# Rework of the state-space stage: half-size Toeplitz operand on 64-row array tiles, tanh-based gate, double-buffered u and gate tiles, and a matching new layout in expand, scan and contract

A Trainium2 kernel in Tile, reviewed for correctness before it was run.

## The reference

~~~python
import numpy as np
import jax
import jax.numpy as jnp
def _softmax(x, axis=-1):
    return jax.nn.softmax(x, axis=axis)
def _gelu(x):
    return jax.nn.gelu(x, approximate=True)
def _silu(x):
    return jax.nn.silu(x)
def _sigmoid(x):
    return jax.nn.sigmoid(x)
def _layernorm(x, axis=-1, eps=1e-5):
    m = jnp.mean(x, axis=axis, keepdims=True)
    v = jnp.var(x, axis=axis, keepdims=True)
    return (x - m) / jnp.sqrt(v + eps)
def _scatter_add(tgt, idx, src, axis=0):
    return tgt.at[idx].add(src)
def _segment_sum(src, seg, n):
    return jax.ops.segment_sum(src, seg, n)
kernel_name = 'mk_metaformer_d2_conv_nhwc96_ecd697'
def setup_inputs(seed: int = 0):
    np.random.seed(seed)
    _w = jnp.asarray
    def _rec_inputs():
        import jax
        import jax.numpy as jnp
        _gk = jax.random.key(seed)
        x = 7.572e-06 + 1 * jax.random.normal(jax.random.fold_in(_gk, 1), (32, 56, 56, 96), jnp.float32)
        return x
    x = _rec_inputs()
    def _L0_conv_setup():
        import jax, jax.numpy as jnp
        import numpy as np
        WS = 7
        HEADS = 3
        HD = 32
        HIDDEN = 96
        DISP = WS // 2
        NEG_INF = float('-inf')
        def _relative_indices():
            idx = np.array([[i, j] for i in range(WS) for j in range(WS)])
            rel = idx[None, :, :] - idx[:, None, :] + WS - 1
            return rel.astype(np.int32)
        def _upper_lower_mask():
            m = np.zeros((WS * WS, WS * WS), dtype=np.float32)
            m[-DISP * WS:, :-DISP * WS] = NEG_INF
            m[:-DISP * WS, -DISP * WS:] = NEG_INF
            return m
        key = jax.random.key(seed)
        ks = jax.random.split(key, 6)
        B, H, W = (32, 56, 56)
        inner = HEADS * HD
        return {'x': jax.random.normal(ks[0], (B, H, W, HIDDEN), jnp.float32), 'w_qkv': jax.random.normal(ks[1], (HIDDEN, inner * 3), jnp.float32) * 0.05, 'b_qkv': jax.random.normal(ks[2], (inner * 3,), jnp.float32) * 0.05, 'pos_embedding': jax.random.normal(ks[3], (2 * WS - 1, 2 * WS - 1), jnp.float32), 'w_out': jax.random.normal(ks[4], (inner, HIDDEN), jnp.float32) * 0.05, 'b_out': jax.random.normal(ks[5], (HIDDEN,), jnp.float32) * 0.05}
    _L0_conv_all = _L0_conv_setup()
    _L0_conv_in = {k: v for k, v in _L0_conv_all.items() if k in ('w_qkv', 'b_qkv', 'pos_embedding', 'w_out', 'b_out', )}
    del _L0_conv_all
    def _L0_ffn_setup():
        import jax, jax.numpy as jnp
        import numpy as np
        def _float_quantize(x, exp_bits, man_bits):
            bias = 2 ** (exp_bits - 1) - 1
            _, e = jnp.frexp(x)
            e = e - 1
            e = jnp.maximum(e, 1 - bias)
            scale = jnp.exp2((e - man_bits).astype(x.dtype))
            q = jnp.round(x / scale) * scale
            max_val = jnp.asarray((2.0 - 2.0 ** (-man_bits)) * 2.0 ** bias, x.dtype)
            q = jnp.where(jnp.abs(q) > max_val, jnp.sign(q) * jnp.inf, q)
            return jnp.where(x == 0, jnp.zeros_like(x), q)
        EXP_MUL, MAN_MUL = (5, 2)
        EXP_ACC, MAN_ACC = (5, 10)
        q_mul = lambda x: _float_quantize(x, EXP_MUL, MAN_MUL)
        q_acc = lambda x: _float_quantize(x, EXP_ACC, MAN_ACC)
        def _qlinear(x, W, b):
            y = q_acc(jnp.einsum('bsk,nk->bsn', q_mul(x), q_mul(W)))
            return q_acc(y + q_mul(b))
        key = jax.random.key(seed)
        ks = jax.random.split(key, 5)
        n_embd, hidden = (96, 4 * 96)
        B, S = (16, 4096)
        s_in = 1.0 / np.sqrt(n_embd)
        s_h = 1.0 / np.sqrt(hidden)
        return {'x': jax.random.normal(ks[0], (B, S, n_embd), jnp.float32), 'W1': jax.random.normal(ks[1], (hidden, n_embd), jnp.float32) * s_in, 'b1': jax.random.normal(ks[2], (hidden,), jnp.float32) * s_in, 'W2': jax.random.normal(ks[3], (n_embd, hidden), jnp.float32) * s_h, 'b2': jax.random.normal(ks[4], (n_embd,), jnp.float32) * s_h}
    _L0_ffn_all = _L0_ffn_setup()
    _L0_ffn_in = {k: v for k, v in _L0_ffn_all.items() if k in ('W1', 'b1', 'W2', 'b2', )}
    del _L0_ffn_all
    def _L1_conv_setup():
        import jax, jax.numpy as jnp
        import numpy as np
        CH = 96
        E = 2 * CH
        S = 16
        LN_EPS = 0.001
        def _layernorm(x, gamma, beta):
            mean = jnp.mean(x, axis=-1, keepdims=True)
            var = jnp.mean(jnp.square(x - mean), axis=-1, keepdims=True)
            return (x - mean) / jnp.sqrt(var + LN_EPS) * gamma + beta
        def _ssm_scan(u, A, B, C, D):
            Bn, H, W, Ech = u.shape
            u_t = jnp.moveaxis(u, 2, 0)
            def step(state, u_w):
                st = state * A + u_w[..., None] * B
                y = jnp.sum(st * C, axis=-1) + S * u_w * D
                return (st, y)
            init = jnp.zeros((Bn, H, Ech, S), dtype=u.dtype)
            _, y = jax.lax.scan(step, init, u_t)
            return jnp.moveaxis(y, 0, 2)
        key = jax.random.key(seed)
        ks = jax.random.split(key, 8)
        inputs = jax.random.normal(ks[0], (8, 128, 128, CH), dtype=jnp.float32)
        scale = 0.05
        return {'inputs': inputs, 'ln_gamma': jnp.ones((CH,), jnp.float32), 'ln_beta': jnp.zeros((CH,), jnp.float32), 'W_expand': jax.random.normal(ks[1], (CH, E), jnp.float32) * scale, 'W_gate': jax.random.normal(ks[2], (CH, E), jnp.float32) * scale, 'A': jax.random.normal(ks[3], (E, S), jnp.float32) * scale, 'B': jax.random.normal(ks[4], (E, S), jnp.float32) * scale, 'C': jax.random.normal(ks[5], (E, S), jnp.float32) * scale, 'D': jnp.zeros((E,), jnp.float32), 'W_out': jax.random.normal(ks[6], (E, CH), jnp.float32) * scale}
    _L1_conv_all = _L1_conv_setup()
    _L1_conv_in = {k: v for k, v in _L1_conv_all.items() if k in ('ln_gamma', 'ln_beta', 'W_expand', 'W_gate', 'A', 'B', 'C', 'D', 'W_out', )}
    del _L1_conv_all
    def _L1_ffn_setup():
        import jax, jax.numpy as jnp
        import numpy as np
        def _float_quantize(x, exp_bits, man_bits):
            bias = 2 ** (exp_bits - 1) - 1
            _, e = jnp.frexp(x)
            e = e - 1
            e = jnp.maximum(e, 1 - bias)
            scale = jnp.exp2((e - man_bits).astype(x.dtype))
            q = jnp.round(x / scale) * scale
            max_val = jnp.asarray((2.0 - 2.0 ** (-man_bits)) * 2.0 ** bias, x.dtype)
            q = jnp.where(jnp.abs(q) > max_val, jnp.sign(q) * jnp.inf, q)
            return jnp.where(x == 0, jnp.zeros_like(x), q)
        EXP_MUL, MAN_MUL = (5, 2)
        EXP_ACC, MAN_ACC = (5, 10)
        q_mul = lambda x: _float_quantize(x, EXP_MUL, MAN_MUL)
        q_acc = lambda x: _float_quantize(x, EXP_ACC, MAN_ACC)
        def _qlinear(x, W, b):
            y = q_acc(jnp.einsum('bsk,nk->bsn', q_mul(x), q_mul(W)))
            return q_acc(y + q_mul(b))
        key = jax.random.key(seed)
        ks = jax.random.split(key, 5)
        n_embd, hidden = (96, 4 * 96)
        B, S = (16, 4096)
        s_in = 1.0 / np.sqrt(n_embd)
        s_h = 1.0 / np.sqrt(hidden)
        return {'x': jax.random.normal(ks[0], (B, S, n_embd), jnp.float32), 'W1': jax.random.normal(ks[1], (hidden, n_embd), jnp.float32) * s_in, 'b1': jax.random.normal(ks[2], (hidden,), jnp.float32) * s_in, 'W2': jax.random.normal(ks[3], (n_embd, hidden), jnp.float32) * s_h, 'b2': jax.random.normal(ks[4], (n_embd,), jnp.float32) * s_h}
    _L1_ffn_all = _L1_ffn_setup()
    _L1_ffn_in = {k: v for k, v in _L1_ffn_all.items() if k in ('W1', 'b1', 'W2', 'b2', )}
    del _L1_ffn_all
    return {
        "x": x,
        "L0_conv_w_qkv": _L0_conv_in["w_qkv"],
        "L0_conv_b_qkv": _L0_conv_in["b_qkv"],
        "L0_conv_pos_embedding": _L0_conv_in["pos_embedding"],
        "L0_conv_w_out": _L0_conv_in["w_out"],
        "L0_conv_b_out": _L0_conv_in["b_out"],
        "L0_ffn_W1": _L0_ffn_in["W1"],
        "L0_ffn_b1": _L0_ffn_in["b1"],
        "L0_ffn_W2": _L0_ffn_in["W2"],
        "L0_ffn_b2": _L0_ffn_in["b2"],
        "L1_conv_ln_gamma": _L1_conv_in["ln_gamma"],
        "L1_conv_ln_beta": _L1_conv_in["ln_beta"],
        "L1_conv_W_expand": _L1_conv_in["W_expand"],
        "L1_conv_W_gate": _L1_conv_in["W_gate"],
        "L1_conv_A": _L1_conv_in["A"],
        "L1_conv_B": _L1_conv_in["B"],
        "L1_conv_C": _L1_conv_in["C"],
        "L1_conv_D": _L1_conv_in["D"],
        "L1_conv_W_out": _L1_conv_in["W_out"],
        "L1_ffn_W1": _L1_ffn_in["W1"],
        "L1_ffn_b1": _L1_ffn_in["b1"],
        "L1_ffn_W2": _L1_ffn_in["W2"],
        "L1_ffn_b2": _L1_ffn_in["b2"],
    }
def reference(x, L0_conv_w_qkv, L0_conv_b_qkv, L0_conv_pos_embedding, L0_conv_w_out, L0_conv_b_out, L0_ffn_W1, L0_ffn_b1, L0_ffn_W2, L0_ffn_b2, L1_conv_ln_gamma, L1_conv_ln_beta, L1_conv_W_expand, L1_conv_W_gate, L1_conv_A, L1_conv_B, L1_conv_C, L1_conv_D, L1_conv_W_out, L1_ffn_W1, L1_ffn_b1, L1_ffn_W2, L1_ffn_b2):
    import jax
    import jax.numpy as jnp
    def _L0_conv_ref(x, w_qkv, b_qkv, pos_embedding, w_out, b_out):
        import jax, jax.numpy as jnp
        import numpy as np
        WS = 7
        HEADS = 3
        HD = 32
        HIDDEN = 96
        DISP = WS // 2
        NEG_INF = float('-inf')
        def _relative_indices():
            idx = np.array([[i, j] for i in range(WS) for j in range(WS)])
            rel = idx[None, :, :] - idx[:, None, :] + WS - 1
            return rel.astype(np.int32)
        def _upper_lower_mask():
            m = np.zeros((WS * WS, WS * WS), dtype=np.float32)
            m[-DISP * WS:, :-DISP * WS] = NEG_INF
            m[:-DISP * WS, -DISP * WS:] = NEG_INF
            return m
        B, H, W, _ = x.shape
        nw_h, nw_w = (H // WS, W // WS)
        nw = nw_h * nw_w
        scale = HIDDEN ** (-0.5)
        rel = jnp.asarray(_relative_indices())
        ul_mask = jnp.asarray(_upper_lower_mask())
        xs = jnp.roll(x, (-DISP, -DISP), axis=(1, 2))
        qkv = xs @ w_qkv + b_qkv
        q, k, v = jnp.split(qkv, 3, axis=-1)
        def to_windows(e):
            e = e.reshape(B, nw_h, WS, nw_w, WS, HEADS, HD)
            e = e.transpose(0, 5, 1, 3, 2, 4, 6)
            return e.reshape(B, HEADS, nw, WS * WS, HD)
        q, k, v = (to_windows(q), to_windows(k), to_windows(v))
        att = jnp.einsum('bhwid,bhwjd->bhwij', q, k) * scale
        att = att + pos_embedding[rel[:, :, 0], rel[:, :, 1]]
        att = att.at[:, :, -nw_w:].add(ul_mask)
        att = jax.nn.softmax(att, axis=-1)
        out = jnp.einsum('bhwij,bhwjd->bhwid', att, v)
        out = out.reshape(B, HEADS, nw_h, nw_w, WS, WS, HD)
        out = out.transpose(0, 2, 4, 3, 5, 1, 6).reshape(B, H, W, HEADS * HD)
        out = out @ w_out + b_out
        out = jnp.roll(out, (DISP, DISP), axis=(1, 2))
        return out
    def _L0_ffn_ref(x, W1, b1, W2, b2):
        import jax, jax.numpy as jnp
        import numpy as np
        def _float_quantize(x, exp_bits, man_bits):
            bias = 2 ** (exp_bits - 1) - 1
            _, e = jnp.frexp(x)
            e = e - 1
            e = jnp.maximum(e, 1 - bias)
            scale = jnp.exp2((e - man_bits).astype(x.dtype))
            q = jnp.round(x / scale) * scale
            max_val = jnp.asarray((2.0 - 2.0 ** (-man_bits)) * 2.0 ** bias, x.dtype)
            q = jnp.where(jnp.abs(q) > max_val, jnp.sign(q) * jnp.inf, q)
            return jnp.where(x == 0, jnp.zeros_like(x), q)
        EXP_MUL, MAN_MUL = (5, 2)
        EXP_ACC, MAN_ACC = (5, 10)
        q_mul = lambda x: _float_quantize(x, EXP_MUL, MAN_MUL)
        q_acc = lambda x: _float_quantize(x, EXP_ACC, MAN_ACC)
        def _qlinear(x, W, b):
            y = q_acc(jnp.einsum('bsk,nk->bsn', q_mul(x), q_mul(W)))
            return q_acc(y + q_mul(b))
        h = jax.nn.relu(_qlinear(x, W1, b1))
        y = _qlinear(h, W2, b2)
        return y
    def _L1_conv_ref(inputs, ln_gamma, ln_beta, W_expand, W_gate, A, B, C, D, W_out):
        import jax, jax.numpy as jnp
        import numpy as np
        CH = 96
        E = 2 * CH
        S = 16
        LN_EPS = 0.001
        def _layernorm(x, gamma, beta):
            mean = jnp.mean(x, axis=-1, keepdims=True)
            var = jnp.mean(jnp.square(x - mean), axis=-1, keepdims=True)
            return (x - mean) / jnp.sqrt(var + LN_EPS) * gamma + beta
        def _ssm_scan(u, A, B, C, D):
            Bn, H, W, Ech = u.shape
            u_t = jnp.moveaxis(u, 2, 0)
            def step(state, u_w):
                st = state * A + u_w[..., None] * B
                y = jnp.sum(st * C, axis=-1) + S * u_w * D
                return (st, y)
            init = jnp.zeros((Bn, H, Ech, S), dtype=u.dtype)
            _, y = jax.lax.scan(step, init, u_t)
            return jnp.moveaxis(y, 0, 2)
        x = _layernorm(inputs, ln_gamma, ln_beta)
        x_proj = jnp.einsum('bhwc,ce->bhwe', x, W_expand)
        gate = jax.nn.sigmoid(jnp.einsum('bhwc,ce->bhwe', x, W_gate))
        ssm_out = _ssm_scan(x_proj, A, B, C, D)
        gated = gate * ssm_out
        return jnp.einsum('bhwe,ec->bhwc', gated, W_out)
    def _L1_ffn_ref(x, W1, b1, W2, b2):
        import jax, jax.numpy as jnp
        import numpy as np
        def _float_quantize(x, exp_bits, man_bits):
            bias = 2 ** (exp_bits - 1) - 1
            _, e = jnp.frexp(x)
            e = e - 1
            e = jnp.maximum(e, 1 - bias)
            scale = jnp.exp2((e - man_bits).astype(x.dtype))
            q = jnp.round(x / scale) * scale
            max_val = jnp.asarray((2.0 - 2.0 ** (-man_bits)) * 2.0 ** bias, x.dtype)
            q = jnp.where(jnp.abs(q) > max_val, jnp.sign(q) * jnp.inf, q)
            return jnp.where(x == 0, jnp.zeros_like(x), q)
        EXP_MUL, MAN_MUL = (5, 2)
        EXP_ACC, MAN_ACC = (5, 10)
        q_mul = lambda x: _float_quantize(x, EXP_MUL, MAN_MUL)
        q_acc = lambda x: _float_quantize(x, EXP_ACC, MAN_ACC)
        def _qlinear(x, W, b):
            y = q_acc(jnp.einsum('bsk,nk->bsn', q_mul(x), q_mul(W)))
            return q_acc(y + q_mul(b))
        h = jax.nn.relu(_qlinear(x, W1, b1))
        y = _qlinear(h, W2, b2)
        return y
    def _gn(v, G=32, eps=1e-5):
        B_, H_, W_, C_ = v.shape
        g = v.reshape(B_, H_, W_, G, C_ // G)
        m = jnp.mean(g, axis=(1, 2, 4), keepdims=True)
        s = jnp.var(g, axis=(1, 2, 4), keepdims=True)
        return ((g - m) / jnp.sqrt(s + eps)).reshape(v.shape)
    def _ln_c(v, eps=1e-6):
        m = jnp.mean(v, axis=-1, keepdims=True)
        s = jnp.var(v, axis=-1, keepdims=True)
        return (v - m) / jnp.sqrt(s + eps)
    def _ln_t(v, eps=1e-5):
        m = jnp.mean(v, axis=-1, keepdims=True)
        s = jnp.var(v, axis=-1, keepdims=True)
        return (v - m) / jnp.sqrt(s + eps)
    def _to_tokens(v):
        B_, H_, W_, C_ = v.shape
        return v.reshape(B_, H_ * W_, C_)
    def _from_tokens(t, like):
        return t.reshape(like.shape)
    x = x + _L0_conv_ref(_ln_c(x), L0_conv_w_qkv, L0_conv_b_qkv, L0_conv_pos_embedding, L0_conv_w_out, L0_conv_b_out)
    t = _to_tokens(x)
    t = t + _L0_ffn_ref(_ln_t(t), L0_ffn_W1, L0_ffn_b1, L0_ffn_W2, L0_ffn_b2)
    x = _from_tokens(t, x)
    x = x + _L1_conv_ref(_ln_c(x), L1_conv_ln_gamma, L1_conv_ln_beta, L1_conv_W_expand, L1_conv_W_gate, L1_conv_A, L1_conv_B, L1_conv_C, L1_conv_D, L1_conv_W_out)
    t = _to_tokens(x)
    t = t + _L1_ffn_ref(_ln_t(t), L1_ffn_W1, L1_ffn_b1, L1_ffn_W2, L1_ffn_b2)
    x = _from_tokens(t, x)
    return x
~~~

## The kernel before

This version passed the check below.

~~~python
from contextlib import ExitStack
import concourse.bass as bass
import concourse.tile as tile
from concourse import mybir
from concourse.masks import make_identity
from concourse._compat import with_exitstack
F32 = mybir.dt.float32
F16 = mybir.dt.float16
F8 = mybir.dt.float8e5
AF = mybir.ActivationFunctionType
ALU = mybir.AluOpType
AX = mybir.AxisListType
C = 96
HW = 56
WS = 7
SH = 3
NH = 3
HD = 32
HID = 4 * C
E = 2 * C
NS = 16
TP = 2 * HW
G = 7
NBLK = 4
NRP = NBLK * G
NTOK = G * TP
NWB = 16
NPAIR = NWB // 2
W2 = WS * WS
OVER = 64 - W2
HALF = NPAIR * W2
PADW = HW + SH
SPLITS = ((0, 4), (4, 7))
MASKED = -1.0e30
LNC_EPS = 1e-6
LNT_EPS = 1e-5
SSM_EPS = 1e-3
@with_exitstack
def kernel_body(
    ctx: ExitStack,
    tc: tile.TileContext,
    x: bass.AP,
    w_qkv: bass.AP,
    b_qkv: bass.AP,
    pos: bass.AP,
    w_out: bass.AP,
    b_out: bass.AP,
    f0_w1: bass.AP,
    f0_b1: bass.AP,
    f0_w2: bass.AP,
    f0_b2: bass.AP,
    gamma: bass.AP,
    beta: bass.AP,
    w_expand: bass.AP,
    w_gate: bass.AP,
    ssm_a: bass.AP,
    ssm_b: bass.AP,
    ssm_c: bass.AP,
    ssm_d: bass.AP,
    ssm_w_out: bass.AP,
    f1_w1: bass.AP,
    f1_b1: bass.AP,
    f1_w2: bass.AP,
    f1_b2: bass.AP,
    out: bass.AP,
):
    nc = tc.nc
    nimg = x.shape[0]
    nblocks = nimg * NBLK
    const = ctx.enter_context(tc.tile_pool(name="const", bufs=1))
    xpool = ctx.enter_context(tc.tile_pool(name="xpool", bufs=6))
    work = ctx.enter_context(tc.tile_pool(name="work", bufs=1))
    two = ctx.enter_context(tc.tile_pool(name="two", bufs=2))
    three = ctx.enter_context(tc.tile_pool(name="three", bufs=3))
    psum = ctx.enter_context(tc.tile_pool(name="psum", bufs=8, space=bass.MemoryType.PSUM))
    dram = ctx.enter_context(tc.tile_pool(name="dram", bufs=1, space=bass.MemoryType.DRAM))
    def bank(name):
        return psum.tile([128, 512], F32, tag="ps", name=name)
    def block_dmas(img, blk):
        def rows(t, h, n):
            return t[img, h : h + 2 * n].rearrange("(g r) w c -> (r w) g c", r=2)
        def row(t, h):
            return t[img, h]
        h0 = 2 * G * blk + SH
        if h0 + 2 * G <= HW:
            return [(slice(0, TP), slice(0, G), lambda t: rows(t, h0, G))]
        n = (HW - h0) // 2
        wrapped = (h0 + 2 * n + 2) % HW
        return [
            (slice(0, TP), slice(0, n), lambda t: rows(t, h0, n)),
            (slice(0, HW), n, lambda t: row(t, HW - 1)),
            (slice(HW, TP), n, lambda t: row(t, 0)),
            (slice(0, TP), slice(n + 1, G), lambda t: rows(t, wrapped, G - n - 1)),
        ]
    xtiles = {}
    def load(i):
        if i >= nblocks:
            return
        xb = xpool.tile([TP, G, C], F32, tag="xb", name=f"xb_{i}")
        for parts, pairs, src in block_dmas(i // NBLK, i % NBLK):
            nc.sync.dma_start(xb[parts, pairs, :], src(x))
        xtiles[i] = xb
    def store(i):
        xb = xtiles.pop(i)
        for parts, pairs, dst in block_dmas(i // NBLK, i % NBLK):
            nc.sync.dma_start(dst(out), xb[parts, pairs, :])
    load(0)
    ident = const.tile([128, 128], F32, name="ident")
    make_identity(nc, ident)
    neg_half = const.tile([TP, G], F32, name="neg_half")
    nc.gpsimd.memset(neg_half, -0.5)
    wqkv = const.tile([C + 1, 3 * C], F32, name="wqkv")
    nc.scalar.dma_start(wqkv[0:C, :], w_qkv)
    nc.scalar.dma_start(wqkv[C : C + 1, :], b_qkv[None, :])
    wo = const.tile([C + 1, C], F32, name="wo")
    nc.scalar.dma_start(wo[0:C, :], w_out)
    nc.scalar.dma_start(wo[C : C + 1, :], b_out[None, :])
    ffns = []
    for n, (w1, b1, w2, b2) in enumerate(((f0_w1, f0_b1, f0_w2, f0_b2), (f1_w1, f1_b1, f1_w2, f1_b2))):
        w1s = three.tile([128, 3, C], F32, tag="tmp", name=f"w1s_{n}")
        nc.scalar.dma_start(w1s, w1.rearrange("(h p) c -> p h c", p=128))
        pt = bank(f"w1t_{n}")
        for h in range(3):
            nc.tensor.transpose(pt[0:C, h * 128 : (h + 1) * 128], w1s[:, h, :], ident)
        w1q = const.tile([C, HID], F8, name=f"w1q_{n}")
        nc.vector.tensor_copy(w1q, pt[0:C, 0:HID], saturate=False)
        w2s = three.tile([C, HID], F32, tag="tmp", name=f"w2s_{n}")
        nc.scalar.dma_start(w2s, w2)
        pt = bank(f"w2t_{n}")
        for h in range(3):
            nc.tensor.transpose(pt[:, h * C : (h + 1) * C], w2s[:, h * 128 : (h + 1) * 128], ident[0:C, 0:C])
        w2q = const.tile([128, 3, C], F8, name=f"w2q_{n}")
        nc.vector.tensor_copy(w2q, pt[:, 0 : 3 * C].rearrange("p (h c) -> p h c", h=3), saturate=False)
        b1s = const.tile([128, 3], F32, name=f"b1s_{n}")
        nc.scalar.dma_start(b1s, b1.rearrange("(h p) -> p h", p=128))
        b1e = const.tile([128, 3], F8, name=f"b1e_{n}")
        nc.vector.tensor_copy(b1e, b1s, saturate=False)
        b1q = const.tile([128, 3], F32, name=f"b1q_{n}")
        nc.vector.tensor_copy(b1q, b1e)
        b2s = three.tile([TP, C], F32, tag="tmp", name=f"b2s_{n}")
        nc.scalar.dma_start(b2s, b2[None, :].to_broadcast([TP, C]))
        b2e = const.tile([TP, C], F8, name=f"b2e_{n}")
        nc.vector.tensor_copy(b2e, b2s, saturate=False)
        b2q = const.tile([TP, C], F16, name=f"b2q_{n}")
        nc.vector.tensor_copy(b2q, b2e)
        ffns.append((w1q, b1q, w2q, b2q))
    gam = const.tile([C, 1], F32, name="gam")
    nc.scalar.dma_start(gam, gamma[:, None])
    bet = const.tile([C, 1], F32, name="bet")
    nc.scalar.dma_start(bet, beta[:, None])
    weg = const.tile([C, 2 * E], F32, name="weg")
    nc.scalar.dma_start(weg[:, 0:E], w_expand)
    nc.scalar.dma_start(weg[:, E : 2 * E], w_gate)
    wso = const.tile([C, 2, C], F32, name="wso")
    nc.scalar.dma_start(wso, ssm_w_out.rearrange("(h p) c -> p h c", p=C))
    bias1 = const.tile([128, W2], F32, name="bias1")
    nc.vector.memset(bias1, 0.0)
    for iy in range(WS):
        for ix in range(WS):
            for par in range(2):
                p = par * 64 + iy * WS + ix
                eng = nc.scalar if par else nc.sync
                eng.dma_start(
                    bias1[p : p + 1, :].rearrange("p (a b) -> p a b", a=WS),
                    pos[None, WS - 1 - iy : 2 * WS - 1 - iy, WS - 1 - ix : 2 * WS - 1 - ix],
                )
    bias = const.tile([128, NPAIR, W2], F32, name="bias")
    nc.vector.tensor_copy(bias, bias1[:, None, :].to_broadcast([128, NPAIR, W2]))
    cut = (WS - SH) * WS
    mask = const.tile([128, W2], F32, name="mask")
    nc.vector.memset(mask, 0.0)
    nc.vector.memset(mask[:, cut:W2], MASKED)
    low = const.tile([128, W2], F32, name="low")
    nc.vector.memset(low, 0.0)
    nc.vector.memset(low[:, 0:cut], MASKED)
    for par in range(2):
        half = mask[par * 64 : par * 64 + 64, :]
        nc.gpsimd.affine_select(
            out=half, in_=half, pattern=[[0, W2]], compare_op=ALU.is_ge, fill=0.0, base=cut - 1, channel_multiplier=-1
        )
        half = low[par * 64 : par * 64 + 64, :]
        nc.gpsimd.affine_select(
            out=half, in_=half, pattern=[[0, W2]], compare_op=ALU.is_ge, fill=0.0, base=-cut, channel_multiplier=1
        )
    nc.vector.tensor_add(mask, mask, low)
    bias_last = const.tile([128, NPAIR, W2], F32, name="bias_last")
    nc.vector.tensor_copy(bias_last, bias)
    nc.vector.tensor_tensor(
        bias_last[:, NPAIR // 2 :, :],
        bias[:, NPAIR // 2 :, :],
        mask[:, None, :].to_broadcast([128, NPAIR // 2, W2]),
        ALU.add,
    )
    abc = three.tile([C, 3, 2, NS], F32, tag="tmp", name="ssm_abc")
    for n, src in enumerate((ssm_a, ssm_b, ssm_c)):
        nc.scalar.dma_start(abc[:, n], src.rearrange("(h p) s -> p h s", p=C))
    a_t, b_t, c_t = abc[:, 0], abc[:, 1], abc[:, 2]
    d_t = const.tile([C, 2], F32, name="ssm_d")
    nc.scalar.dma_start(d_t, ssm_d.rearrange("(h p) -> p h", p=C))
    powers = work.tile([C, 2, HW, NS], F32, tag="u", name="powers")
    nc.gpsimd.tensor_copy(powers[:, :, 0, :], b_t)
    for t in range(1, HW):
        nc.gpsimd.tensor_tensor(powers[:, :, t, :], powers[:, :, t - 1, :], a_t, ALU.mult)
    nc.gpsimd.tensor_tensor(powers, powers, c_t[:, :, None, :].to_broadcast([C, 2, HW, NS]), ALU.mult)
    taps = three.tile([C, 2, 2 * HW], F32, tag="tmp", name="taps")
    nc.vector.memset(taps, 0.0)
    nc.vector.tensor_reduce(taps[:, :, HW:], powers, op=ALU.add, axis=AX.X)
    nc.vector.scalar_tensor_tensor(taps[:, :, HW], d_t, float(NS), taps[:, :, HW], op0=ALU.mult, op1=ALU.add)
    taps_d = dram.tile([E, 2 * HW], F32, name="taps_d")
    nc.sync.dma_start(taps_d.rearrange("(h p) t -> p h t", p=C), taps)
    toep = const.tile([TP, E, TP], F32, name="toep")
    nc.gpsimd.memset(toep[:, 0 : E // 2, :], 0.0)
    nc.vector.memset(toep[:, E // 2 :, :], 0.0)
    for w in range(HW):
        nc.sync.dma_start(toep[w : w + 1, :, 0:HW], taps_d[None, :, HW - w : 2 * HW - w])
    nc.sync.dma_start(toep[HW:TP, :, HW:TP], toep[0:HW, :, 0:HW])
    xws, prs = [], []
    for n in range(2):
        xw = const.tile([C + 1, NTOK + OVER], F32, name=f"xw_{n}")
        nc.vector.memset(xw[C : C + 1, :], 1.0)
        nc.vector.memset(xw[0:C, NTOK:], 0.0)
        xws.append(xw)
    ot = const.tile([C + 1, 2 * G, HW], F32, name="ot")
    nc.vector.memset(ot[C : C + 1, :, :], 1.0)
    qT = const.tile([C, NTOK + OVER], F32, name="qT")
    nc.vector.memset(qT[:, NTOK:], 0.0)
    for n in range(3):
        pr = const.tile([128, HALF + OVER], F32, name=f"pr_{n}")
        nc.vector.memset(pr[:, HALF:], 0.0)
        prs.append(pr)
    def layernorm(xb, name, scale, shift):
        s = three.tile([TP, G], F32, tag="ln_s", name=f"s_{name}")
        nc.vector.tensor_reduce(s, xb, op=ALU.add, axis=AX.X)
        xc = three.tile([TP, G, C], F32, tag="tmp", name=f"xc_{name}")
        nc.vector.scalar_tensor_tensor(
            xc, s[:, :, None].to_broadcast([TP, G, C]), -1.0 / C, xb, op0=ALU.mult, op1=ALU.add
        )
        sq = three.tile([TP, G, C], F32, tag="tmp", name=f"sq_{name}")
        nc.scalar.activation(sq, xc, AF.Square)
        v = three.tile([TP, G], F32, tag="ln_v", name=f"v_{name}")
        nc.vector.tensor_reduce(v, sq, op=ALU.add, axis=AX.X)
        nc.vector.tensor_scalar(v, v, scale / C, shift, op0=ALU.mult, op1=ALU.add)
        nc.gpsimd.tensor_tensor(v, v, neg_half, ALU.pow)
        nc.gpsimd.tensor_tensor(xc, xc, v[:, :, None].to_broadcast([TP, G, C]), ALU.mult)
        return xc
    def transposed(xn, name):
        banks = []
        for g0, g1 in SPLITS:
            pt = bank(f"tr_{name}_{g0}")
            for g in range(g0, g1):
                nc.tensor.transpose(pt[0:C, (g - g0) * TP : (g - g0 + 1) * TP], xn[:, g, :], ident[0:TP, 0:TP])
            banks.append(pt[0:C, 0 : (g1 - g0) * TP])
        return banks
    def add_to(xb, g0, g1, po):
        nc.vector.tensor_tensor(
            xb[:, g0:g1, :], po[0:TP, 0 : (g1 - g0) * C].rearrange("p (g c) -> p g c", c=C), xb[:, g0:g1, :], ALU.add
        )
    state = {}
    def attention_qkv(i, xn):
        xt = work.tile([C, 2 * G, PADW], F32, tag="xt", name=f"xt_{i}")
        for (g0, g1), pt in zip(SPLITS, transposed(xn, f"a{i}")):
            nc.scalar.copy(xt[:, 2 * g0 : 2 * g1, 0:HW], pt.rearrange("c (h w) -> c h w", w=HW))
        nc.gpsimd.tensor_copy(xt[:, :, HW:PADW], xt[:, :, 0:SH])
        xw = xws[i % 2]
        for wr in range(2):
            nc.scalar.copy(
                xw[0:C, wr * HALF : (wr + 1) * HALF].rearrange("c (w a b) -> c w a b", a=WS, b=WS),
                xt[:, wr * WS : (wr + 1) * WS, SH:PADW].rearrange("c a (w b) -> c w a b", b=WS),
            )
        kT = work.tile([C, NTOK], F32, tag="kT", name=f"kT_{i}")
        for wr in range(2):
            cols = slice(wr * HALF, (wr + 1) * HALF)
            for n, dst in ((0, qT), (1, kT)):
                pq = bank(f"qk_{i}_{wr}_{n}")
                nc.tensor.matmul(pq[0:C, 0:HALF], wqkv[:, n * C : (n + 1) * C], xw[:, cols], start=True, stop=True)
                if n == 0:
                    nc.scalar.copy(dst[:, cols], pq[0:C, 0:HALF])
                else:
                    nc.vector.tensor_copy(dst[:, cols], pq[0:C, 0:HALF])
        v = work.tile([128, NPAIR, C], F32, tag="v", name=f"v_{i}")
        for wr in range(2):
            pv = bank(f"pv_{i}_{wr}")
            for j in range(8):
                w = wr * 8 + j
                p0 = (w % 2) * 64
                nc.tensor.matmul(
                    pv[p0 : p0 + 64, (j // 2) * C : (j // 2 + 1) * C],
                    xw[:, w * W2 : w * W2 + 64],
                    wqkv[:, 2 * C : 3 * C],
                    start=True,
                    stop=True,
                )
            nc.scalar.copy(v[:, wr * 4 : (wr + 1) * 4, :], pv[:, 0 : 4 * C].rearrange("p (w c) -> p w c", c=C))
        state[i] = (v, kT)
    def attention_scores(i):
        v, kT = state[i]
        probs = []
        for h in range(NH):
            ps = bank(f"ps_{i}_{h}")
            hp = slice(h * HD, (h + 1) * HD)
            for w in range(NWB):
                p0 = (w % 2) * 64
                nc.tensor.matmul(
                    ps[p0 : p0 + 64, (w // 2) * W2 : (w // 2 + 1) * W2],
                    qT[hp, w * W2 : w * W2 + 64],
                    kT[hp, w * W2 : (w + 1) * W2],
                    start=True,
                    stop=True,
                )
            pr = prs[h]
            pa = pr[:, 0:HALF]
            p3 = pa.rearrange("p (w k) -> p w k", k=W2)
            bt = bias_last if i % NBLK == NBLK - 1 else bias
            nc.vector.scalar_tensor_tensor(
                pa, ps[:, 0:HALF], float(C) ** -0.5, bt.rearrange("p w k -> p (w k)"), op0=ALU.mult, op1=ALU.add
            )
            mx = three.tile([128, NPAIR], F32, tag="mx", name=f"mx_{i}_{h}")
            nc.vector.tensor_reduce(mx, p3, op=ALU.max, axis=AX.X)
            nc.gpsimd.tensor_tensor(p3, p3, mx[:, :, None].to_broadcast([128, NPAIR, W2]), ALU.subtract)
            nc.scalar.activation(pa, pa, AF.Exp)
            sm = three.tile([128, NPAIR], F32, tag="sm", name=f"sm_{i}_{h}")
            nc.vector.tensor_reduce(sm, p3, op=ALU.add, axis=AX.X)
            nc.vector.reciprocal(sm, sm)
            nc.gpsimd.tensor_tensor(p3, p3, sm[:, :, None].to_broadcast([128, NPAIR, W2]), ALU.mult)
            probs.append(pr)
        state[i] = (v, probs)
    def attention_back(i):
        v, probs = state.pop(i)
        xb = xtiles[i]
        po = [bank(f"av_{i}_{par}") for par in range(2)]
        for h in range(NH):
            pp = bank(f"pp_{i}_{h}")
            for w in range(NWB):
                p0 = (w % 2) * 64
                n0 = (w // 2) * W2
                nc.tensor.matmul(
                    pp[p0 : p0 + 64, n0 : n0 + W2],
                    probs[h][:, n0 : n0 + 64],
                    ident[:, p0 : p0 + W2],
                    start=True,
                    stop=True,
                )
            pT = two.tile([128, HALF], F32, tag="pT", name=f"pT_{i}_{h}")
            if h % 2 == 0:
                nc.scalar.copy(pT, pp[:, 0:HALF])
            else:
                nc.vector.tensor_copy(pT, pp[:, 0:HALF])
            for w in range(NWB):
                p0 = (w % 2) * 64
                n0 = (w // 2) * W2
                nc.tensor.matmul(
                    po[w % 2][h * HD : (h + 1) * HD, n0 : n0 + W2],
                    v[p0 : p0 + W2, w // 2, h * HD : (h + 1) * HD],
                    pT[p0 : p0 + W2, n0 : n0 + W2],
                    start=True,
                    stop=True,
                )
        for wr in range(2):
            rows = slice(wr * WS, (wr + 1) * WS)
            src = [
                po[par][0:C, wr * 4 * W2 : (wr + 1) * 4 * W2].rearrange("c (w a b) -> c w a b", a=WS, b=WS)
                for par in range(2)
            ]
            main = ot[0:C, rows, SH : SH + 7 * WS].rearrange("c a (w b) -> c w a b", b=WS)
            nc.scalar.copy(main[:, 0:7:2], src[0])
            nc.vector.tensor_copy(main[:, 1:7:2], src[1][:, 0:3])
            nc.vector.tensor_copy(ot[0:C, rows, HW - WS + SH : HW], src[1][:, 3, :, 0 : WS - SH])
            nc.vector.tensor_copy(ot[0:C, rows, 0:SH], src[1][:, 3, :, WS - SH : WS])
        for g0, g1 in SPLITS:
            pr = bank(f"pr_{i}_{g0}")
            for g in range(g0, g1):
                nc.tensor.matmul(
                    pr[0:TP, (g - g0) * C : (g - g0 + 1) * C],
                    ot[:, 2 * g : 2 * g + 2, :].rearrange("c h w -> c (h w)"),
                    wo,
                    start=True,
                    stop=True,
                )
            add_to(xb, g0, g1, pr)
    def ffn(i, layer, xn):
        w1q, b1q, w2q, b2q = ffns[layer]
        xb = xtiles[i]
        nm = f"f{layer}_{i}"
        xq = two.tile([C, NTOK], F8, tag="xq", name=f"xq_{nm}")
        for (g0, g1), pt in zip(SPLITS, transposed(xn, nm)):
            nc.scalar.copy(xq[:, g0 * TP : g1 * TP], pt, saturate=False)
        for g0, g1 in SPLITS:
            n = (g1 - g0) * TP
            h16 = two.tile([128, 3, 4 * TP], F16, tag="h16", name=f"h16_{nm}_{g0}")
            hq = two.tile([128, 3, 4 * TP], F8, tag="hq", name=f"hq_{nm}_{g0}")
            for hc in range(3):
                ph = bank(f"ph_{nm}_{g0}_{hc}")
                nc.tensor.matmul(
                    ph[:, 0:n], w1q[:, hc * 128 : (hc + 1) * 128], xq[:, g0 * TP : g1 * TP], start=True, stop=True
                )
                nc.scalar.copy(h16[:, hc, 0:n], ph[:, 0:n])
                nc.vector.tensor_scalar(
                    h16[:, hc, 0:n], h16[:, hc, 0:n], b1q[:, hc : hc + 1], 0.0, op0=ALU.add, op1=ALU.max
                )
            nc.vector.tensor_copy(hq[:, :, 0:n], h16[:, :, 0:n], saturate=False)
            py = bank(f"py_{nm}_{g0}")
            for g in range(g1 - g0):
                for hc in range(3):
                    nc.tensor.matmul(
                        py[0:TP, g * C : (g + 1) * C],
                        hq[:, hc, g * TP : (g + 1) * TP],
                        w2q[:, hc, :],
                        start=(hc == 0),
                        stop=(hc == 2),
                    )
            y16 = two.tile([TP, 4, C], F16, tag="y16", name=f"y16_{nm}_{g0}")
            ng = g1 - g0
            nc.scalar.copy(y16[:, 0:ng, :], py[0:TP, 0 : ng * C].rearrange("p (g c) -> p g c", c=C))
            nc.vector.tensor_tensor(
                y16[:, 0:ng, :], y16[:, 0:ng, :], b2q[:, None, :].to_broadcast([TP, ng, C]), ALU.add
            )
            nc.gpsimd.tensor_tensor(xb[:, g0:g1, :], xb[:, g0:g1, :], y16[:, 0:ng, :], ALU.add)
    def expand(i, xn, u, gt):
        xs = work.tile([C, NTOK], F32, tag="xs", name=f"xs_{i}")
        for (g0, g1), pt in zip(SPLITS, transposed(xn, f"e{i}")):
            nc.scalar.activation(xs[:, g0 * TP : g1 * TP], pt, AF.Identity, bias=bet, scale=gam)
        for g in range(G):
            pu = bank(f"pu_{i}_{g}")
            nc.tensor.matmul(pu[0:TP, 0 : 2 * E], xs[:, g * TP : (g + 1) * TP], weg, start=True, stop=True)
            rp = (i % NBLK) * G + g
            nc.vector.tensor_copy(u[:, rp, :], pu[0:TP, 0:E])
            nc.scalar.copy(gt[:, rp, :], pu[0:TP, E : 2 * E])
    def scan(n, u, gt):
        for blk in range(NBLK):
            part = gt[:, blk * G : (blk + 1) * G, :]
            nc.scalar.activation(part, part, AF.Sigmoid)
        for e0 in range(0, E, 16):
            py = bank(f"scan_{n}_{e0}")
            for e in range(16):
                nc.tensor.matmul(
                    py[0:TP, e * NRP : (e + 1) * NRP], toep[:, e0 + e, :], u[:, :, e0 + e], start=True, stop=True
                )
            part = gt[:, :, e0 : e0 + 16]
            nc.vector.tensor_tensor(
                part, py[0:TP, 0 : 16 * NRP].rearrange("p (e r) -> p r e", r=NRP), part, ALU.mult
            )
    def contract(i, gt):
        xb = xtiles[i]
        for g0, g1 in SPLITS:
            po = bank(f"so_{i}_{g0}")
            for ga in range(g0, g1, 2):
                gb = min(ga + 2, g1)
                pt = bank(f"gt_{i}_{ga}")
                for g in range(ga, gb):
                    for hf in range(2):
                        n0 = ((g - ga) * 2 + hf) * TP
                        nc.tensor.transpose(
                            pt[0:C, n0 : n0 + TP],
                            gt[:, (i % NBLK) * G + g, hf * C : (hf + 1) * C],
                            ident[0:TP, 0:TP],
                        )
                gT = two.tile([C, 4 * TP], F32, tag="gT", name=f"gT_{i}_{ga}")
                n = (gb - ga) * 2 * TP
                nc.scalar.copy(gT[:, 0:n], pt[0:C, 0:n])
                for g in range(ga, gb):
                    for hf in range(2):
                        n0 = ((g - ga) * 2 + hf) * TP
                        nc.tensor.matmul(
                            po[0:TP, (g - g0) * C : (g - g0 + 1) * C],
                            gT[:, n0 : n0 + TP],
                            wso[:, hf, :],
                            start=(hf == 0),
                            stop=(hf == 1),
                        )
            add_to(xb, g0, g1, po)
    u = work.tile([TP, NRP, E], F32, tag="u", name="u")
    gt = work.tile([TP, NRP, E], F32, tag="gt", name="gt")
    for i in range(nblocks + NBLK + 1):
        j, k = i - 1, i - 1 - NBLK
        in_a, in_b, in_c = i < nblocks, 0 <= j < nblocks, 0 <= k < nblocks
        if in_a:
            xa = layernorm(xtiles[i], f"a{i}", 1.0, LNC_EPS)
        if in_b:
            xf = layernorm(xtiles[j], f"f{j}", 1.0, LNT_EPS)
        if in_c:
            contract(k, gt)
        if in_a:
            attention_qkv(i, xa)
        if in_c:
            xc = layernorm(xtiles[k], f"g{k}", 1.0, LNT_EPS)
        if in_b:
            ffn(j, 0, xf)
        if in_a:
            attention_scores(i)
        if in_b:
            xe = layernorm(xtiles[j], f"e{j}", 1.0 + SSM_EPS, SSM_EPS * LNC_EPS)
        if in_c:
            ffn(k, 1, xc)
            store(k)
        load(i + 1)
        if in_b:
            expand(j, xe, u, gt)
            if j % NBLK == NBLK - 1:
                scan(j // NBLK, u, gt)
        if in_a:
            attention_back(i)
_INS = [
    "x",
    "L0_conv_w_qkv",
    "L0_conv_b_qkv",
    "L0_conv_pos_embedding",
    "L0_conv_w_out",
    "L0_conv_b_out",
    "L0_ffn_W1",
    "L0_ffn_b1",
    "L0_ffn_W2",
    "L0_ffn_b2",
    "L1_conv_ln_gamma",
    "L1_conv_ln_beta",
    "L1_conv_W_expand",
    "L1_conv_W_gate",
    "L1_conv_A",
    "L1_conv_B",
    "L1_conv_C",
    "L1_conv_D",
    "L1_conv_W_out",
    "L1_ffn_W1",
    "L1_ffn_b1",
    "L1_ffn_W2",
    "L1_ffn_b2",
]
def kernel(**inputs):
    import numpy as _np
    import concourse.bacc as _bacc
    import concourse.tile as _tile
    from concourse import mybir as _mybir
    from concourse.bass_utils import run_bass_kernel_spmd as _run
    nc = _bacc.Bacc("TRN2", target_bir_lowering=False, num_devices=1)
    arrays, args = {}, []
    for name in _INS:
        a = _np.ascontiguousarray(inputs[name])
        arrays[f"in_{name}_dram"] = a
        args.append(nc.dram_tensor(f"in_{name}_dram", a.shape, _mybir.dt.from_np(a.dtype), kind="ExternalInput").ap())
    shape = inputs["x"].shape
    args.append(nc.dram_tensor("out_0_dram", shape, _mybir.dt.float32, kind="ExternalOutput").ap())
    with _tile.TileContext(nc) as tc:
        kernel_body(tc, *args)
    r = _run(nc, [arrays], core_ids=[0])
    return r.results[0]["out_0_dram"]
~~~

## The change

The block-diagonal Toeplitz operand, half of which was zeros, is replaced by one 56-wide copy per image row, kept at partitions 0 and 64. Each scan matmul then uses a 64x64 corner of the array, and the four (row, channel-half) combinations can run side by side. The sigmoid becomes 0.5·(1 + tanh(z/2)): the 0.5 is folded into the taps, the tanh is applied as the gate leaves PSUM, and the +1 is fused into the gating multiply. The SBUF saved pays for two sets of `u` and `gt`, so one image can be contracted while the next is expanded.

~~~diff
--- before.py
+++ after.py
@@ -17,8 +17,11 @@
 NH = 3
 HD = 32
 HID = 4 * C
 E = 2 * C
+EH = E // 2
+RS = 64
+UNIT = 16
 NS = 16
 TP = 2 * HW
 G = 7
 NBLK = 4
@@ -205,16 +208,16 @@
     taps = three.tile([C, 2, 2 * HW], F32, tag="tmp", name="taps")
     nc.vector.memset(taps, 0.0)
     nc.vector.tensor_reduce(taps[:, :, HW:], powers, op=ALU.add, axis=AX.X)
     nc.vector.scalar_tensor_tensor(taps[:, :, HW], d_t, float(NS), taps[:, :, HW], op0=ALU.mult, op1=ALU.add)
+    nc.vector.tensor_scalar_mul(taps, taps, 0.5)
     taps_d = dram.tile([E, 2 * HW], F32, name="taps_d")
     nc.sync.dma_start(taps_d.rearrange("(h p) t -> p h t", p=C), taps)
-    toep = const.tile([TP, E, TP], F32, name="toep")
-    nc.gpsimd.memset(toep[:, 0 : E // 2, :], 0.0)
-    nc.vector.memset(toep[:, E // 2 :, :], 0.0)
+    toep = const.tile([128, E, HW], F32, name="toep")
     for w in range(HW):
-        nc.sync.dma_start(toep[w : w + 1, :, 0:HW], taps_d[None, :, HW - w : 2 * HW - w])
-    nc.sync.dma_start(toep[HW:TP, :, HW:TP], toep[0:HW, :, 0:HW])
+        eng = nc.scalar if w % 2 else nc.sync
+        eng.dma_start(toep[w : w + 1, :, :], taps_d[None, :, HW - w : 2 * HW - w])
+    nc.sync.dma_start(toep[RS : RS + HW, :, :], toep[0:HW, :, :])
     xws, prs = [], []
     for n in range(2):
         xw = const.tile([C + 1, NTOK + OVER], F32, name=f"xw_{n}")
         nc.vector.memset(xw[C : C + 1, :], 1.0)
@@ -223,8 +226,14 @@
     ot = const.tile([C + 1, 2 * G, HW], F32, name="ot")
     nc.vector.memset(ot[C : C + 1, :, :], 1.0)
     qT = const.tile([C, NTOK + OVER], F32, name="qT")
     nc.vector.memset(qT[:, NTOK:], 0.0)
+    xs = const.tile([C, G, 2, RS], F32, name="xs")
+    nc.vector.memset(xs[:, :, :, HW:], 0.0)
+    us, gts = [], []
+    for n in range(2):
+        us.append(const.tile([128, NRP, E], F32, name=f"u_{n}"))
+        gts.append(const.tile([128, NRP, 2, EH], F32, name=f"gt_{n}"))
     for n in range(3):
         pr = const.tile([128, HALF + OVER], F32, name=f"pr_{n}")
         nc.vector.memset(pr[:, HALF:], 0.0)
         prs.append(pr)
@@ -415,71 +424,105 @@
                 y16[:, 0:ng, :], y16[:, 0:ng, :], b2q[:, None, :].to_broadcast([TP, ng, C]), ALU.add
             )
             nc.gpsimd.tensor_tensor(xb[:, g0:g1, :], xb[:, g0:g1, :], y16[:, 0:ng, :], ALU.add)
     def expand(i, xn, u, gt):
-        xs = work.tile([C, NTOK], F32, tag="xs", name=f"xs_{i}")
         for (g0, g1), pt in zip(SPLITS, transposed(xn, f"e{i}")):
-            nc.scalar.activation(xs[:, g0 * TP : g1 * TP], pt, AF.Identity, bias=bet, scale=gam)
-        for g in range(G):
-            pu = bank(f"pu_{i}_{g}")
-            nc.tensor.matmul(pu[0:TP, 0 : 2 * E], xs[:, g * TP : (g + 1) * TP], weg, start=True, stop=True)
-            rp = (i % NBLK) * G + g
-            nc.vector.tensor_copy(u[:, rp, :], pu[0:TP, 0:E])
-            nc.scalar.copy(gt[:, rp, :], pu[0:TP, E : 2 * E])
+            nc.scalar.activation(
+                xs[:, g0:g1, :, 0:HW],
+                pt.rearrange("c (g r w) -> c g r w", r=2, w=HW),
+                AF.Identity,
+                bias=bet,
+                scale=gam,
+            )
+        for g0 in range(0, G, 2):
+            n = min(2, G - g0)
+            rp = (i % NBLK) * G + g0
+            pu = bank(f"pu_{i}_{g0}")
+            pg = bank(f"pg_{i}_{g0}")
+            for g in range(n):
+                nc.tensor.matmul(
+                    pu[:, g * E : (g + 1) * E],
+                    xs[:, g0 + g, :, :].rearrange("c r w -> c (r w)"),
+                    weg[:, 0:E],
+                    start=True,
+                    stop=True,
+                )
+                for r in range(2):
+                    for eh in range(2):
+                        nc.tensor.matmul(
+                            pg[eh * RS : (eh + 1) * RS, (g * 2 + r) * EH : (g * 2 + r + 1) * EH],
+                            xs[:, g0 + g, r, :],
+                            weg[:, E + eh * EH : E + (eh + 1) * EH],
+                            start=True,
+                            stop=True,
+                        )
+            nc.vector.tensor_copy(u[:, rp : rp + n, :], pu[:, 0 : n * E].rearrange("p (g e) -> p g e", e=E))
+            nc.scalar.activation(
+                gt[:, rp : rp + n, :, :],
+                pg[:, 0 : n * E].rearrange("p (g r e) -> p g r e", r=2, e=EH),
+                AF.Tanh,
+                scale=0.5,
+            )
     def scan(n, u, gt):
-        for blk in range(NBLK):
-            part = gt[:, blk * G : (blk + 1) * G, :]
-            nc.scalar.activation(part, part, AF.Sigmoid)
-        for e0 in range(0, E, 16):
-            py = bank(f"scan_{n}_{e0}")
-            for e in range(16):
-                nc.tensor.matmul(
-                    py[0:TP, e * NRP : (e + 1) * NRP], toep[:, e0 + e, :], u[:, :, e0 + e], start=True, stop=True
-                )
-            part = gt[:, :, e0 : e0 + 16]
-            nc.vector.tensor_tensor(
-                part, py[0:TP, 0 : 16 * NRP].rearrange("p (e r) -> p r e", r=NRP), part, ALU.mult
-            )
+        for e0 in range(0, EH, UNIT):
+            py = [bank(f"scan_{n}_{e0}_{r}") for r in range(2)]
+            for e in range(UNIT):
+                for r in range(2):
+                    for eh in range(2):
+                        ch = eh * EH + e0 + e
+                        nc.tensor.matmul(
+                            py[r][eh * RS : eh * RS + HW, e * NRP : (e + 1) * NRP],
+                            toep[r * RS : r * RS + HW, ch, :],
+                            u[r * RS : r * RS + HW, :, ch],
+                            start=True,
+                            stop=True,
+                        )
+            for r in range(2):
+                part = gt[0 : RS + HW, :, r, e0 : e0 + UNIT]
+                nc.vector.scalar_tensor_tensor(
+                    part,
+                    part,
+                    1.0,
+                    py[r][0 : RS + HW, 0 : UNIT * NRP].rearrange("p (e q) -> p q e", q=NRP),
+                    op0=ALU.add,
+                    op1=ALU.mult,
+                )
     def contract(i, gt):
         xb = xtiles[i]
         for g0, g1 in SPLITS:
             po = bank(f"so_{i}_{g0}")
             for ga in range(g0, g1, 2):
                 gb = min(ga + 2, g1)
                 pt = bank(f"gt_{i}_{ga}")
                 for g in range(ga, gb):
-                    for hf in range(2):
-                        n0 = ((g - ga) * 2 + hf) * TP
-                        nc.tensor.transpose(
-                            pt[0:C, n0 : n0 + TP],
-                            gt[:, (i % NBLK) * G + g, hf * C : (hf + 1) * C],
-                            ident[0:TP, 0:TP],
-                        )
-                gT = two.tile([C, 4 * TP], F32, tag="gT", name=f"gT_{i}_{ga}")
-                n = (gb - ga) * 2 * TP
-                nc.scalar.copy(gT[:, 0:n], pt[0:C, 0:n])
+                    for r in range(2):
+                        half = pt[0:C, (g - ga) * 256 : (g - ga + 1) * 256].rearrange("c (h r w) -> c h r w", h=2, r=2)
+                        nc.tensor.transpose(half[:, :, r, :], gt[:, (i % NBLK) * G + g, r, :], ident)
+                gT = two.tile([C, 2, 2, 2, HW], F32, tag="gT", name=f"gT_{i}_{ga}")
+                n = gb - ga
+                nc.scalar.copy(
+                    gT[:, 0:n].rearrange("c g h r w -> c (g h r) w"),
+                    pt[0:C, 0 : n * 256].rearrange("c (s w) -> c s w", w=RS)[:, :, 0:HW],
+                )
                 for g in range(ga, gb):
-                    for hf in range(2):
-                        n0 = ((g - ga) * 2 + hf) * TP
+                    for eh in range(2):
                         nc.tensor.matmul(
                             po[0:TP, (g - g0) * C : (g - g0 + 1) * C],
-                            gT[:, n0 : n0 + TP],
-                            wso[:, hf, :],
-                            start=(hf == 0),
-                            stop=(hf == 1),
+                            gT[:, g - ga, eh, :, :].rearrange("c r w -> c (r w)"),
+                            wso[:, eh, :],
+                            start=(eh == 0),
+                            stop=(eh == 1),
                         )
             add_to(xb, g0, g1, po)
-    u = work.tile([TP, NRP, E], F32, tag="u", name="u")
-    gt = work.tile([TP, NRP, E], F32, tag="gt", name="gt")
     for i in range(nblocks + NBLK + 1):
         j, k = i - 1, i - 1 - NBLK
         in_a, in_b, in_c = i < nblocks, 0 <= j < nblocks, 0 <= k < nblocks
         if in_a:
             xa = layernorm(xtiles[i], f"a{i}", 1.0, LNC_EPS)
         if in_b:
             xf = layernorm(xtiles[j], f"f{j}", 1.0, LNT_EPS)
         if in_c:
-            contract(k, gt)
+            contract(k, gts[(k // NBLK) % 2])
         if in_a:
             attention_qkv(i, xa)
         if in_c:
             xc = layernorm(xtiles[k], f"g{k}", 1.0, LNT_EPS)
@@ -493,8 +536,9 @@
             ffn(k, 1, xc)
             store(k)
         load(i + 1)
         if in_b:
+            u, gt = us[(j // NBLK) % 2], gts[(j // NBLK) % 2]
             expand(j, xe, u, gt)
             if j % NBLK == NBLK - 1:
                 scan(j // NBLK, u, gt)
         if in_a:
~~~

## The check

The check is the build for the chip, then a run in the instruction-level simulator with its race detector on. The run must end, and the outputs must be finite and agree with the reference within bounds. The ways it can end:

A. it passes
B. a data race: two accesses to the same memory (SBUF, PSUM or DRAM) that nothing orders, a PSUM bank conflict among them
C. a semaphore race: a wait that different increments can meet, or an increment or clear that is not ordered with a wait and can change what the wait sees
D. deadlock or hang: instructions wait on each other for ever, whether the build finds the cycle, the simulator stops, or the run times out
E. NaN or inf turns up in an output or on the way
F. wrong values: finite, but they differ from the reference by more than the check allows
G. a read of memory that was never written or still holds another tile's data, or an access out of bounds
H. the build refuses the kernel: no space, an operand or instruction that the hardware rules do not allow, or a check of the builder such as low-precision accumulation
I. the chip stops the program with an error

## The review, before the run

**SBUF space.** `toep` falls from 86016 to 43008 bytes per partition. The two `u` and two `gt` tiles cost 4 × 21504 = 86016, and `xs` costs 3584. In `work`, tag "u" shrinks to the 7168 of `powers`, and "gt" and "xs" leave. The total is about 209.8 kB, against 212.2 kB before, so it fits.

**Names and slots.** The tiles in `us` and `gts` have distinct names, as `xw_0` and `xw_1` already had, so they do not share a slot. PSUM needs at most two or three live banks per stage out of eight. No slot cycle is visible.

**Buffer reuse.** At trip i, `contract(k, gts[(k // NBLK) % 2])` runs with k = j − 4. It therefore reads the other buffer from the one `expand(j, …)` fills. Reuse two images later is an ordinary tracked write-after-read.

**expand.** `xs` is 64 wide per row, and its columns 56..63 are zeroed once. `pu` is written on all 128 partitions. `pg[eh * RS : (eh + 1) * RS, …]` has M = 64, so it also covers all 128. Both evacuations read only written data. The `(g r e)` layout of `pg` matches `gt`.

**Numerics.** `taps` times 0.5, `AF.Tanh` with `scale=0.5`, and `(gt + 1.0) * py` together give sigmoid(z)·y. This is right.

**scan operands.** `toep[r * RS : r * RS + HW]` and `u[r * RS : r * RS + HW, :, ch]` start at the same partition, 0 or 64. Only loaded rows of `toep` are read, because 56..63 and 120..127 are skipped. The two row tiles write different banks, `py[0]` and `py[1]`. The two column tiles write different quadrants, so there is no collision between row tiles.

**contract.** The transpose output `half[:, :, r, :]` is [96, 2, 64] in order (eh, w). The copy drops w ≥ 56, and `gT` is ordered (g h r w) to match `wso[:, eh, :]`. The values come out right. The three-dimensional transpose output is a small builder risk.

**scan evacuation: least trust.** Each matmul writes `py[r][eh * RS : eh * RS + HW, …]`. That is partitions 0..55 for eh = 0 and 64..119 for eh = 1, since `toep` has only HW = 56 columns. The vector instruction then reads `py[r][0 : RS + HW, 0 : UNIT * NRP]`, which is partitions 0..119. Partitions 56..63 of `py[r]`, over 448 columns, are written by nothing in this tile's life.

The Trainium skill's PSUM page says that on inactive partitions of a written quadrant the written-bit is set but the data stays as it was. Rounding up to the quadrant therefore does not fill the gap. By the first scan the eight banks have been through many tiles, such as the 128-partition `ps`, `pv`, `pu` and `pg`. Rows 56..63 thus hold an earlier tile's bytes, and the simulator refuses such a read.

The values would hardly matter on silicon. `gt` rows 56..63 become garbage, and columns w ≥ 56 are dropped.

The older code avoids this situation. Its attention matmuls take 64 stationary columns (`qT[hp, w * W2 : w * W2 + 64]`, with `OVER` padding), so rows 49..63 get written before a 128-partition read. The new scan has no such padding. Stopping at 120 excludes the upper gap but not the middle one. No line writes or memsets those eight rows, so this suspicion stays open. The first scan, at j = 3, would trip it.

Chances: A 12%, B 1%, C 1%, D 1%, E 6%, F 2%, G 72%, H 4%, I 1%.

Forecast: G

## The result

The version was refused by the build.

~~~text
ValueError: Not enough space for pool "three" with 8.25 kb per partition, max_allocated=0 in MemoryType.SB. There was 1.40625 kb per partition left
  Pool allocated at kernel.py:77
  line 586, in kernel: kernel_body(tc, *args)
~~~

## The repair

A later version passed the same check. Against the failing version:

~~~diff
--- before.py
+++ after.py
@@ -200,7 +200,10 @@
     a_t, b_t, c_t = abc[:, 0], abc[:, 1], abc[:, 2]
     d_t = const.tile([C, 2], F32, name="ssm_d")
     nc.scalar.dma_start(d_t, ssm_d.rearrange("(h p) -> p h", p=C))
-    powers = work.tile([C, 2, HW, NS], F32, tag="u", name="powers")
+    us = [const.tile([128, NRP, E], F32, name=f"u_{n}") for n in range(2)]
+    gts = [const.tile([128, NRP, 2, EH], F32, name=f"gt_{n}") for n in range(2)]
+    powers = us[1][0:C].rearrange("p a b -> p (a b)")[:, 0 : 2 * HW * NS]
+    powers = powers.rearrange("p (h t s) -> p h t s", h=2, s=NS)
     nc.gpsimd.tensor_copy(powers[:, :, 0, :], b_t)
     for t in range(1, HW):
         nc.gpsimd.tensor_tensor(powers[:, :, t, :], powers[:, :, t - 1, :], a_t, ALU.mult)
@@ -212,7 +215,9 @@
     nc.vector.tensor_scalar_mul(taps, taps, 0.5)
     taps_d = dram.tile([E, 2 * HW], F32, name="taps_d")
     nc.sync.dma_start(taps_d.rearrange("(h p) t -> p h t", p=C), taps)
-    toep = const.tile([128, E, HW], F32, name="toep")
+    toep_t = const.tile([128, E * HW + RS - HW], F32, name="toep")
+    nc.vector.memset(toep_t[:, E * HW :], 0.0)
+    toep = toep_t[:, 0 : E * HW].rearrange("p (e t) -> p e t", t=HW)
     for w in range(HW):
         eng = nc.scalar if w % 2 else nc.sync
         eng.dma_start(toep[w : w + 1, :, :], taps_d[None, :, HW - w : 2 * HW - w])
@@ -229,10 +234,6 @@
     nc.vector.memset(qT[:, NTOK:], 0.0)
     xs = const.tile([C, G, 2, RS], F32, name="xs")
     nc.vector.memset(xs[:, :, :, HW:], 0.0)
-    us, gts = [], []
-    for n in range(2):
-        us.append(const.tile([128, NRP, E], F32, name=f"u_{n}"))
-        gts.append(const.tile([128, NRP, 2, EH], F32, name=f"gt_{n}"))
     for n in range(3):
         pr = const.tile([128, HALF + OVER], F32, name=f"pr_{n}")
         nc.vector.memset(pr[:, HALF:], 0.0)
@@ -470,19 +471,19 @@
                     for eh in range(2):
                         ch = eh * EH + e0 + e
                         nc.tensor.matmul(
-                            py[r][eh * RS : eh * RS + HW, e * NRP : (e + 1) * NRP],
-                            toep[r * RS : r * RS + HW, ch, :],
+                            py[r][eh * RS : (eh + 1) * RS, e * NRP : (e + 1) * NRP],
+                            toep_t[r * RS : r * RS + HW, ch * HW : ch * HW + RS],
                             u[r * RS : r * RS + HW, :, ch],
                             start=True,
                             stop=True,
                         )
             for r in range(2):
-                part = gt[0 : RS + HW, :, r, e0 : e0 + UNIT]
+                part = gt[:, :, r, e0 : e0 + UNIT]
                 nc.vector.scalar_tensor_tensor(
                     part,
                     part,
                     1.0,
-                    py[r][0 : RS + HW, 0 : UNIT * NRP].rearrange("p (e q) -> p q e", q=NRP),
+                    py[r][:, 0 : UNIT * NRP].rearrange("p (e q) -> p q e", q=NRP),
                     op0=ALU.add,
                     op1=ALU.mult,
                 )
~~~

## Which parts matter

Each of these was run through the same check:

- the repair without its part at lines 232 to 235 (from `us, gts = [], []`) of the failing version: passed the check
- only the part of the repair at lines 203 to 203 (from `powers = work.tile([C, 2, HW, NS], F32, tag="u", name="powers")`) of the failing version: read memory that it had not written, or went out of bounds ("RuntimeError: Attempt to read data for psum tensor scan_0_0_0_2260 (id: 168) accessed memory that's potentially conflicting with /   - tr_e2_0_1775 (line 81, id: 120) /   - pu_3_0_2209 (line 81, id: 160)")
- only the part of the repair at lines 480 to 480 (from `part = gt[0 : RS + HW, :, r, e0 : e0 + UNIT]`) of the failing version: was refused by the build ("AssertionError: scalar_tensor_tensor partition size mismatch: AP[0] has 128 partitions, AP[2] has 120 partitions /   line 586, in kernel: kernel_body(tc, *args) /   line 543, in kernel_body: scan(j // NBLK, u, gt)")
- only the part of the repair at lines 485 to 485 (from `py[r][0 : RS + HW, 0 : UNIT * NRP].rearrange("p (e q) -> p q e", q=NRP`) of the failing version: was refused by the build ("AssertionError: scalar_tensor_tensor partition size mismatch: AP[0] has 120 partitions, AP[2] has 128 partitions /   line 586, in kernel: kernel_body(tc, *args) /   line 543, in kernel_body: scan(j // NBLK, u, gt)")
- the repair without its part at lines 473 to 474 (from `py[r][eh * RS : eh * RS + HW, e * NRP : (e + 1) * NRP],`) of the failing version: read memory that it had not written, or went out of bounds ("RuntimeError: Attempt to read data for psum tensor scan_0_0_0_2257 (id: 168) accessed memory that's potentially conflicting with /   - pp_1_0_987 (line 81, id: 56) /   - tr_e2_0_1772 (line 81, id: 120)")
- the repair without its part at lines 480 to 480 (from `part = gt[0 : RS + HW, :, r, e0 : e0 + UNIT]`) of the failing version: was refused by the build ("AssertionError: scalar_tensor_tensor partition size mismatch: AP[0] has 120 partitions, AP[2] has 128 partitions /   line 587, in kernel: kernel_body(tc, *args) /   line 544, in kernel_body: scan(j // NBLK, u, gt)")

## Why

The build stops because the five SBUF pools need more than a partition offers. They are opened in the order `const`, `xpool`, `work`, `two`, `three`, so the last one gets what is left.

Pool `three` has three buffers of each tag. Its largest `tmp` tile is `[TP, G, C]` in fp32, 7 × 96 × 4 = 2688 bytes. The tags `ln_s`, `ln_v`, `mx` and `sm` take 32 bytes each after rounding up. That makes 3 × (2688 + 128) = 8448 bytes, the "8.25 kb" of the message. The "1.40625 kb" left are 1440 bytes, so 7008 bytes are missing.

The change itself creates the shortage, in bytes per partition:

- `toep` goes from 192 × 112 × 4 = 86016 to 43008: −43008.
- The lists `us` and `gts` add four constant tiles of 21504: +86016.
- `xs` as a constant adds 7 × 2 × 64 × 4 = 3584, and the old `xs` in `work` (3136) goes: +448.
- Tag "gt" leaves `work`: −21504.
- Tag "u" falls from 21504 to the 7168 that `powers` still needs: −14336.

The net growth is +7616. The old pools add up to 212224 bytes and the new ones to 219840. The message implies a limit of 211392 + 1440 = 212832, so the old version had 608 bytes to spare. 7616 − 608 = 7008, which is the shortage.

The cure is the part at line 203. `powers = work.tile([C, 2, HW, NS], F32, tag="u", name="powers")` is used only during setup, yet it held 7168 bytes of `work` for the whole kernel. The repair makes it a view of `us[1]`, which `expand` first fills at j = 4. 1440 + 7168 = 8608 covers 8448 and leaves 160 bytes. With only this part, the program built and reached the simulator. This removes the need for space; it does not hide it.

That run then exposed a second fault, which the refusal had covered: "Attempt to read data for psum tensor scan_0_0_0_2260". The scan matmuls write partitions 0..55 and 64..119 of `py[r]`, while `py[r][0 : RS + HW, 0 : UNIT * NRP]` reads 0..119. Rows 56..63 still belong to earlier tiles of that bank, and the message names `tr_e2_0` and `pu_3_0`.

Lines 473 to 474 cure this. They take 64 stationary columns and write all 64 rows of each half. The repair without them fails with the same kind of read. For the last channel the slice ends at 191 × 56 + 64 = 10760, eight floats past E × HW, so `toep_t` gets 32 bytes of zeroed padding. No run isolates that padding. After it, 128 bytes stay free.

Lines 480 and 485 must change together, since either alone trips the partition-size assertion. Whether both could stay at 120 partitions, with lines 473 to 474 and `toep_t` changed, was not run.

Removing lines 232 to 235 has nothing to do with either fault: the repair without it passed. The second set of `u_n` and `gt_n` tiles evidently takes no further space, which fits same-named tiles sharing a slot.

The pool sums rest on the printed shapes and on rounding to 32 bytes. They reproduce the 8.25 kb of the message exactly; the limit of 212832 is worked back from the 1.40625 kb it reports as left. The 160 bytes between 212832 and 208 KiB are not explained by anything shown.

## On a chip

The refused program never reaches a chip, but the limit is real. The Trainium skill's SBUF page gives about 208 KiB usable of 224 KiB, the rest being scratch for DMA descriptors, and these pools need about 214.7 KiB. For the hidden stale-row read, the code drops columns w ≥ 56 in `contract`, so finite leftovers would not reach the output; no chip run is shown.

## The review in hindsight

The review missed the first failure in its opening paragraph: "The total is about 209.8 kB, against 212.2 kB before, so it fits." The old total is right, at 212224 bytes. The new one should be 219840, ten kB more than stated.

The review's own items show it, once the old sizes in `work`, which it did not list, are put in. −43008 for `toep`, +86016 for `us` and `gts`, +3584 for `xs`, and −14336, −21504 and −3136 in `work` sum to +7616. The change therefore grows the use, while the review reported a drop of 2.4 kB. Setting +7616 against the 768 bytes that the old total left under 208 KiB (212992), or setting 219840 against 208 KiB, would have settled H before any run.

The reading of the scan was correct, and a later run confirmed it. With only the space part of the repair, the simulator refused the read of `scan_0_0_0`, in the first scan as the review said. The argument that rows 56..63 are "written by nothing in this tile's life" is the mechanism. It was the second fault in line, and the forecast asked for the first. H got 4% because the space question had been closed by a wrong sum.

## What to carry to other kernels

When a change moves tiles from a shared or temporary pool to constants, or doubles them, sum the signed differences per partition as well as the totals, and compare with the space that was free before. Look for setup-only tiles that keep a slot all through the kernel; a view of a tile whose first fill comes, and is ordered, after their last read may take their place. When matmul outputs are narrowed to fewer partitions, check that every row a later instruction spans is written, gaps between array tiles included. A build refusal can cover a second fault, so keep checking past it.
